# A change to a kernel

A Trainium2 kernel in raw Bass. Each change is traced through the code before it is run; then its result is given, and at the end why.

## The inputs

From the reference program:

~~~python
kernel_name = 'mk_dlrm_tower_d1_rec_r8_bd5c98'
~~~

The reference program's inputs, by name, type and shape:

~~~text
dense_ctx: float32 [2048, 16]
ids: int32 [2048, 26]
tbl_0: float32 [125000, 32]
tbl_1: float32 [1250, 32]
tbl_2: float32 [125000, 32]
tbl_3: float32 [12500, 32]
tbl_4: float32 [1250, 32]
tbl_5: float32 [125000, 32]
tbl_6: float32 [12500, 32]
tbl_7: float32 [12500, 32]
tbl_8: float32 [12500, 32]
tbl_9: float32 [1000, 32]
tbl_10: float32 [12500, 32]
tbl_11: float32 [1250, 32]
tbl_12: float32 [1000, 32]
tbl_13: float32 [12500, 32]
tbl_14: float32 [1250, 32]
tbl_15: float32 [125000, 32]
tbl_16: float32 [1000, 32]
tbl_17: float32 [1000, 32]
tbl_18: float32 [1250, 32]
tbl_19: float32 [1250, 32]
tbl_20: float32 [125000, 32]
tbl_21: float32 [1250, 32]
tbl_22: float32 [1250, 32]
tbl_23: float32 [1000, 32]
tbl_24: float32 [125000, 32]
tbl_25: float32 [1250, 32]
W_top1: float32 [272, 512]
b_top1: float32 [512]
W_top2: float32 [512, 256]
b_top2: float32 [256]
W_top3: float32 [256, 1]
L0_rec_W1: float32 [128, 26, 26]
L0_rec_b1: float32 [128]
L0_rec_W2: float32 [128, 128, 26]
L0_rec_b2: float32 [128]
~~~

## The kernel

This version passes the check below. Parts that the changes do not touch are left out, as marked.

~~~python
import concourse.bass as bass
from concourse import mybir
from contextlib import ExitStack
F32 = mybir.dt.float32
ALU = mybir.AluOpType
ACT = mybir.ActivationFunctionType
F16 = mybir.dt.float16
BF16 = mybir.dt.bfloat16
P = 128
TOKENS, FIELDS, EMB, DENSE = 2048, 26, 32, 16
H1, H2, TOP1, TOP2 = 128, 128, 512, 256
TILES = TOKENS // P
# ... lines 13 to 15 left out
G = P // EMB
STEPS = P // G
HALF = STEPS // 2
HALVES = 2 * TILES_PER_BLOCK
BANK_STEPS = 4
BANKS_PER_HALF = HALF // BANK_STEPS
BANKS_PER_TILE = 2 * BANKS_PER_HALF
BANKS_PER_BLOCK = TILES_PER_BLOCK * BANKS_PER_TILE
# ... lines 24 to 29 left out
PER8, PER10 = 8, 10
SMALL_PARTS = ROWS8 // PER8
assert SMALL_PARTS * PER10 == ROWS10
SMALL_BLOCKS8, SMALL_BLOCKS10 = N8 * PER8, N10 * PER10
SMALL_CHUNKS = SMALL_BLOCKS8 + SMALL_BLOCKS10
SPLITS = 3
LAST_BLOCK = BLOCKS - 1
NA, NB_, NC = 8, 9, 9
A0, B0, C0 = 0, 8, 17
assert NB_ == NC and NA == 8
OFF_BC = [2 * sum(NB_ - x for x in range(d)) for d in range(NB_)]
WITHIN_BC = NB_ * (NB_ + 1)
OFF_A = [WITHIN_BC + sum(NA - x for x in range(d)) for d in range(NA)]
WITHIN = WITHIN_BC + NA * (NA + 1) // 2
CROSS = NA * NB_
MIXED = NA + NB_
FIRST = WITHIN + 1
SECOND = CROSS + MIXED
COLS = FIRST + SECOND
ONE = FIELDS
FIELDS1 = FIELDS + 1
SECOND_FROM = 4
SECOND_FIELDS = FIELDS1 - SECOND_FROM
# ... lines 53 to 55 left out
ROW_C = ROW_B + NB_ * WID_B
# ... lines 57 to 66 left out
FOLD = CROSS // SHARES
FULL = SECOND + FOLD
ROWS2 = max(GRAM, ALL2, FULL)
assert FOLD * SHARES == CROSS and ROWS2 <= P
DENSE_PAIRS = [(a, b) for a in range(SPLITS) for b in range(SPLITS) if a + b < 2 * SPLITS - 2]
# ... lines 72 to 75 left out
def build(nc, dense, ids, tables, w_top1, w_top2, w1, w2, vectors, ids_small, rows_small, out):
    ctx = ExitStack()
    with ctx:
        def sb(name, shape, dt=F32):
            return ctx.enter_context(nc.sbuf_tensor(name, shape, dt))
        def sem(name):
            return ctx.enter_context(nc.semaphore(name))
        ids_all = sb("ids_all", [P, TILES, FIELDS], mybir.dt.int32)
        rows = [sb(f"rows{i}", [P, FIELDS * EMB]) for i in range(2)]
        raw = sb("raw", [P, STEPS, FIELDS])
        sums_flat = sb("sums", [P, FIELDS1 * W])
        sums = sums_flat[:, :].rearrange("p (j c) -> p j c", c=W)
        pairs = [sb(f"pairs{i}", [P, HALF, COLS])[:, :, :] for i in range(2)]
        diag = [sb(f"diag{i}", [P, HALF, FIELDS1, G])[:, :, :, :] for i in range(2)]
        def onehots_in(flat, at):
            eight = flat[0:SMALL_PARTS, at:at + SMALL_BLOCKS8 * P // 2].bitcast(BF16).rearrange(
                "p (a f n) -> p a f n", a=PER8, n=P)
            at += SMALL_BLOCKS8 * P // 2
            ten = flat[0:SMALL_PARTS, at:at + SMALL_BLOCKS10 * P // 2].bitcast(BF16).rearrange(
                "p (a f n) -> p a f n", a=PER10, n=P)
            return eight, ten
        trip1 = sb("trip1", [P, FIELDS1, BLOCK])
        trip2 = sb("trip2", [P, KEPT, BLOCK])
        first_onehots = onehots_in(trip1[:, :, :].rearrange("p j n -> p (j n)"), 0)
        second_onehots = onehots_in(pairs[1].rearrange("p t c -> p (t c)"), 0)
        later_onehots = onehots_in(sums_flat, 0)
        small_parts = sb("small_parts", [SMALL_PARTS, SMALL_CHUNKS, SPLITS, EMB], BF16)
        ids_int = sb("ids_int", [P, NSMALL * P], mybir.dt.int32)
        ids_half = [sb(f"ids_half{i}", [SMALL_PARTS, NSMALL * P], F16) for i in range(2)]
        early = pairs[0].rearrange("p t c -> p (t c)")
        small_rows = early[:, 0:SMALL_CHUNKS * EMB]
        dense_rows = early[:, SMALL_CHUNKS * EMB:SMALL_CHUNKS * EMB + TILES * DENSE].rearrange(
            "p (t d) -> p t d", d=DENSE)
        early = trip2[:, :, :].rearrange("p j n -> p (j n)")
        dense_parts = early[:, 0:TOKENS // 2].bitcast(BF16).rearrange("p (t s d) -> p t s d", s=STACK, d=DENSE)
        at = TOKENS // 2
        top1_dense = early[0:DENSE, at:at + TOP1]
        at += TOP1
        top_parts = early[0:DENSE, at:at + SPLITS * TOP1 // 2].bitcast(BF16).rearrange("p (s n) -> p s n", n=TOP1)
        weights1 = sb("weights1", [P, FIELDS1, P])
# ... lines 116 to 118 left out
        identity = sb("identity", [P, P])
# ... lines 120 to 127 left out
        late = sb("late", [P, max(FIELDS1 * FIRST, 8 * BLOCK)])
# ... lines 129 to 131 left out
        wide1 = late[:, 0:FIELDS1 * FIRST].rearrange("p (j c) -> p j c", c=FIRST)
# ... lines 133 to 139 left out
        row_int = sb("row_int", [P, PER8 + PER10], mybir.dt.int32)
        row_of = sb("row_of", [P, PER8 + PER10])
        acc_first = [ctx.enter_context(nc.psum_tensor(f"acc_first{i}", [P, 512], F32)) for i in range(2)]
        acc_second = [ctx.enter_context(nc.psum_tensor(f"acc_second{i}", [P, 512], F32)) for i in range(2)]
        acc_z = ctx.enter_context(nc.psum_tensor("acc_z", [P, 512], F32))
        acc_look = ctx.enter_context(nc.psum_tensor("acc_look", [P, 512], F32))
        acc_mlp = [ctx.enter_context(nc.psum_tensor(f"acc_mlp{i}", [P, 512], F32)) for i in range(2)]
        ring = [acc_z, acc_look] + acc_mlp
        ids_loaded = sem("ids_loaded")
        w1_loaded = sem("w1_loaded")
# ... lines 150 to 155 stand in the diff
        identity_ready = sem("identity_ready")
        identity_ones = sem("identity_ones")
        identity_b_ready = sem("identity_b_ready")
        consts_ready = sem("consts_ready")
        pair_w_ready = sem("pair_w_ready")
        pair_w_raw = sem("pair_w_raw")
        ring_filled = sem("ring_filled")
        ring_emptied = sem("ring_emptied")
# ... lines 164 to 169 left out
        top_split = sem("top_split")
# ... lines 171 to 173 left out
        raw_ready = sem("raw_ready")
        half_ready = sem("half_ready")
        triples_done = sem("triples_done")
# ... lines 177 to 179 left out
        small_rows_loaded = sem("small_rows_loaded")
        small_split = sem("small_split")
# ... lines 182 to 194 left out
        wide1_jobs = [range(j, min(j + 4, FIELDS1)) for j in range(0, FIELDS1, 4)]
# ... lines 196 to 199 left out
        WIDE2_FROM = WIDE1_FROM + len(wide1_jobs)
        JOBS = WIDE2_FROM + len(wide2_jobs)
        CROSS_AFTER, PAIRS_AFTER = 1, 2
        FIRST_RESULTS = 4
        EARLY_AFTER = {1: 4, 3: 5, 5: 6}
        MLP_AFTER = {3: 0, 4: 1, 5: 2, 6: 3, BANKS_PER_TILE - 1: 4}
        LATE_RESULT = 5
        TRIPLES_FIRST = FIELDS // 2
# ... lines 208 to 218 stand in the diff
        assert NA // 2 + PIECES == PER8 and TENS_BY[-1] == PER10
        HALF_STEPS = G + 1 + NB_ + NA + PIECES
        def pair_column(l0, d):
            return OFF_A[d] if l0 == A0 else OFF_BC[d] + (NC - d) * (l0 == C0)
        def pair_run(c0, num, row, wid, n, d):
            return sums[:, c0:c0 + num, row + d:row + d + (wid + 1) * (n - d - 1) + 1:wid + 1]
        def through(i, q, each, more=0):
            return i * (TILES_PER_BLOCK * each) + (q * each + more)
        def columns(q):
            q %= TILES_PER_BLOCK
            return slice(P * q, P * (q + 1))
        def columns_first(q):
            q %= TILES_PER_BLOCK
            return slice(BLOCK + P * q, BLOCK + P * (q + 1))
        def wait_for(eng, semaphore, value):
            if not isinstance(value, int) or value > 0:
                eng.wait_ge(semaphore, value)
        block = ctx.enter_context(nc.Block())
        @block.sync
        def _(sp):
            def load_ids(k):
                sp.dma_start(ids_int[:, :], ids_small[k:k + 1, :].broadcast_to([P, NSMALL * P])
                             ).then_inc(ids_int_loaded, 16)
            def load_w2(n):
                lo, hi = W2_PARTS[n:n + 2]
                sp.dma_start(w2_t[:, lo:hi, :], w2[:, lo:hi, :]).then_inc(w2_loaded[n], 16)
            sp.dma_start(ids_all[:, :, :], ids).then_inc(ids_loaded, 16)
            sp.dma_start(w1_rows, w1.rearrange("i l m -> i (l m)")).then_inc(w1_loaded, 16)
            sp.dma_start(vecs[:, :], vectors).then_inc(vecs_loaded, 16)
            sp.dma_start(dense_rows, dense).then_inc(dense_loaded, 16)
            load_ids(0)
            load_w2(0)
            sp.dma_start(small_rows, rows_small).then_inc(small_rows_loaded, 16)
            for n in range(1, len(W2_PARTS) - 1):
                load_w2(n)
            sp.dma_start(top1_dense, w_top1[H1 + H2:H1 + H2 + DENSE, :]).then_inc(small_loaded, 16)
            sp.dma_start(top1[:, :, :], w_top1[0:H1 + H2, :].rearrange("(m p) n -> p m n", p=P)).then_inc(
                small_loaded, 16)
            sp.dma_start(top2[:, :, :], w_top2.rearrange("(m p) n -> p m n", p=P)).then_inc(small_loaded, 16)
# ... lines 258 to 264 stand in the diff
            load_ids(3)
            def store_y(t):
                sp.wait_ge(mlp_copied, (t + 1) * RESULTS)
                sp.dma_start(out.rearrange("n o -> o n")[:, P * t:P * (t + 1)],
                             y_now[:, columns(t)]).then_inc(y_stored, 16)
            for t in range(TILES):
                cols = columns(t)
                sp.wait_ge(triples_copied, 2 * BANKS_PER_TILE * (t + 1))
                for n in range(FOLDED if t < TILES - 1 else 0):
                    for x in range(SHARES):
                        sp.dma_start(trip2[SECOND:FULL, SHARES * n + x, cols],
                                     trip2[FOLD * x:FOLD * (x + 1), UNFOLDED + n, cols]).then_inc(folded, 16)
                for c in range(GRAM_FIELDS):
                    sp.dma_start(gram[MIXED * c:MIXED * (c + 1), cols],
                                 trip2[CROSS:SECOND, c, cols]).then_inc(gram_ready, 16)
                for c in range(NC - GRAM_FIELDS):
                    sp.dma_start(trip2[SECOND + MIXED * c:SECOND + MIXED * (c + 1), NC, cols],
                                 trip2[CROSS:SECOND, GRAM_FIELDS + c, cols]).then_inc(gram_ready, 16)
                if t + 4 <= TILES:
                    sp.wait_ge(ids_half_ready, t + 4)
# ... lines 285 to 288 left out
            sp.wait_ge(y_stored, 16 * TILES)
        @block.gpsimd
        def _(pool):
            nc.gpsimd.memset(identity[:, :], 1.0).then_inc(identity_ones, 1)
            pool.wait_ge(identity_ones, 1)
            nc.gpsimd.affine_select(out=identity[:, :], in_=identity[:, :], compare_op=ALU.is_equal,
                                    fill=0.0, base=0, pattern=[[-1, P]],
                                    channel_multiplier=1).then_inc(identity_ready, 1)
            for at, per in ((0, PER8), (PER8, PER10)):
# ... lines 298 to 300 left out
            for t in range(TILES):
                wait_for(pool, rows_free, t - 1)
                for f in range(LARGE):
                    nc.gpsimd.indirect_dma_start(
                        out=rows[t % 2][:, EMB * f:EMB * (f + 1)], out_offset=None, in_=tables[f],
# ... lines 306 to 308 left out
        def _(dve):
            def set_ones(n):
                for h in (n, n + 1):
                    nc.vector.memset(pairs[h][:, :, WITHIN:FIRST], 1.0).then_inc(ones_ready, 1)
# ... lines 313 to 318 left out
            nc.vector.tensor_copy(identity_b[:, :], identity[:, :]).then_inc(identity_b_ready, 1)
# ... lines 320 to 322 left out
            for l0, n, wid, at in ((A0, NA, FIELDS, 0), (B0, NB_, WID_B, ROW_B), (C0, NC, NC, ROW_C)):
                m0 = FIELDS - wid
                nc.vector.tensor_tensor(
                    pair_w[:, at:at + n * wid].rearrange("p (l m) -> p l m", m=wid),
# ... lines 327 to 330 left out
            for l0, n, wid, at in ((A0, NA, FIELDS, 0), (B0, NB_, WID_B, ROW_B), (C0, NC, NC, ROW_C)):
                first = l0 * (FIELDS + 1)
                nc.vector.tensor_copy(pair_w[:, at:at + (wid + 1) * (n - 1) + 1:wid + 1],
# ... lines 334 to 344 left out
            def add_wide1(groups):
                for second in (False, True):
                    for l0, n, row, wid, others in groups:
                        for c0, num, base, per_l, lo, by in others:
                            for d in range(n - second):
# ... lines 350 to 352 left out
                                dst = wide1[:, c0:c0 + num, at:at + n - e]
                                step(nc.vector.tensor_tensor(
                                    dst, dst if second else pair_run(c0, num, row, wid, n, e),
                                    strided(first, W + per_l, n - e, lo, num, by), ALU.add))
                    settle()
            def make_wide1(parts):
                if A0 in parts:
                    dve.wait_ge(pair_w_ready, 4)
                    step(nc.vector.tensor_copy(sums[:, ONE, :], pair_w[:, :]))
                    dve.wait_ge(ring_emptied, SUMS_FROM + C0)
                    settle()
                    add_wide1((
                        (A0, NA, 0, FIELDS, [(B0, NB_, 0, FIELDS, B0, 1)]),
                        (B0, NB_, ROW_B, WID_B, [(A0, NA, B0, 1, 0, FIELDS)]),
                    ))
                if C0 in parts:
                    dve.wait_ge(ring_emptied, SUMS_FROM + FIELDS)
                    step(nc.vector.tensor_copy(wide1[:, :, WITHIN], sums[:, :, PAIRS]))
                    add_wide1((
                        (A0, NA, 0, FIELDS, [(C0, NC, 0, FIELDS, C0, 1)]),
                        (B0, NB_, ROW_B, WID_B, [(C0, NC, ROW_B, WID_B, NB_, 1)]),
                        (C0, NC, ROW_C, NC, [(A0, NA, C0, 1, 0, FIELDS), (B0, NB_, ROW_B + NB_, 1, 0, WID_B)]),
                    ))
                    dve.sem_inc(wide_ready, 1)
            def make_wide2():
                dve.wait_ge(wide2_cleared, 1)
                by_c = wide2[:, 0:NC, 0:CROSS].rearrange("p c (a b) -> p c a b", b=NB_)
                rows_a = sums[:, :, 0:ROW_B].rearrange("p j (l m) -> p j l m", m=FIELDS)
                rows_b = sums[:, :, ROW_B:ROW_C].rearrange("p j (l m) -> p j l m", m=WID_B)
                for c in range(NC):
                    step(nc.vector.tensor_tensor(
                        by_c[:, c], rows_a[:, C0 + c, :, B0:C0],
                        rows_a[:, B0:C0, :, C0 + c].rearrange("p b a -> p a b"), ALU.add))
                w_a = pair_w[:, 0:ROW_B].rearrange("p (l m) -> p l m", m=FIELDS)
                w_b = pair_w[:, ROW_B:ROW_C].rearrange("p (l m) -> p l m", m=WID_B)
                step(nc.vector.tensor_copy(wide2[:, ONE1, 0:CROSS].rearrange("p (a b) -> p a b", b=NB_),
                                           w_a[:, :, B0:C0]))
                for c0, num, dst in (
                    (0, GRAM_FIELDS, wide2[:, SLOT_GRAM, 0:GRAM].rearrange("p (c l) -> p c l", l=MIXED)),
                    (GRAM_FIELDS, NC - GRAM_FIELDS, wide2[:, ONE1, SECOND:ALL2].rearrange("p (c l) -> p c l", l=MIXED)),
                ):
                    step(nc.vector.tensor_copy(dst[:, :, 0:NA],
                                               w_a[:, :, C0 + c0:C0 + c0 + num].rearrange("p l c -> p c l")))
                    step(nc.vector.tensor_copy(dst[:, :, NA:MIXED],
                                               w_b[:, :, NB_ + c0:NB_ + c0 + num].rearrange("p l c -> p c l")))
                settle()
                for c in range(NC):
                    step(nc.vector.tensor_tensor(
                        by_c[:, c], by_c[:, c], rows_b[:, 0:NA, :, NB_ + c], ALU.add))
                settle()
                for n in range(FOLDED):
                    step(nc.vector.tensor_copy(
                        wide2[:, SHARES * n:SHARES * (n + 1), SECOND:FULL],
# ... lines 406 to 421 stand in the diff
                for a in range(SPLITS):
                    num = sum(pair[0] == a for pair in DENSE_PAIRS)
                    nc.vector.tensor_copy(dense_parts[:, :, at:at + num, :],
                                          dense_rows.unsqueeze(2).broadcast_to([P, TILES, num, DENSE])
                                          ).then_inc(dense_split, 1)
                    dve.wait_ge(dense_split, 2 * a + 1)
                    if a < SPLITS - 1:
                        nc.vector.tensor_tensor(dense_rows, dense_rows, dense_parts[:, :, at, :],
# ... lines 430 to 444 stand in the diff
                if a == 0 and onehots is later_onehots:
                    wait_for(dve, look_done, through(i, q, 2, 2 * more - 1))
                nc.vector.tensor_scalar(
                    onehots[0][:, a].rearrange("p f n -> p (f n)"), ids_half[buf][:, 0:N8 * P],
                    row_of[0:SMALL_PARTS, a:a + 1], None, ALU.is_equal).then_inc(onehot_ready, 1)
            def find_ten(i, q, more, buf, a, onehots=later_onehots):
                if a == 0 and onehots is later_onehots:
                    wait_for(dve, look_done, through(i, q, 2, 2 * more))
                nc.vector.tensor_scalar(
                    onehots[1][:, a].rearrange("p f n -> p (f n)"), ids_half[buf][:, N8 * P:NSMALL * P],
                    row_of[0:SMALL_PARTS, PER8 + a:PER8 + a + 1], None, ALU.is_equal).then_inc(onehot_ready, 1)
            def find_rows(i, q, more, buf, onehots=later_onehots):
                await_ids(i, q, more)
                for a in range(PER8):
                    find_eight(i, q, more, buf, a, onehots)
                for a in range(PER10):
                    find_ten(i, q, more, buf, a, onehots)
            def add_parts(i, q, more, buf, group, acc=acc_look):
                f, num = ((LARGE, N8), (LARGE + N8, N10))[group]
                dve.wait_ge(look_done, through(i, q, 2, 2 * more + group + 1))
                nc.vector.tensor_reduce(
# ... lines 466 to 472 stand in the diff
                nc.vector.transpose(raw[:, :, :].rearrange("p t f -> p f t"),
                                    rows[q % 2][:, :].rearrange("p (f t) -> p f t", t=EMB)
# ... lines 475 to 482 stand in the diff
                    x = raw[:, HALF * h:HALF * (h + 1), :]
                    bc = x[:, :, B0:FIELDS].rearrange("p t (s l) -> p t s l", s=2)
# ... lines 485 to 491 stand in the diff
                    for d in range(NB_):
# ... lines 493 to 498 stand in the diff
                        nc.vector.tensor_tensor(
                            dst[:, :, OFF_A[d]:OFF_A[d] + NA - d],
                            x[:, :, A0:B0 - d], x[:, :, A0 + d:B0], ALU.mult).then_inc(half_ready, 1)
                        if find and d % 2 == 1:
                            if h == 0:
                                find_eight(i, q, 2, q % 2, d // 2)
                            else:
                                find_ten(i, q, 2, q % 2, d // 2)
                    for n in range(PIECES):
                        at = slice(HALF // PIECES * n, HALF // PIECES * (n + 1))
                        nc.vector.tensor_tensor(
                            dst[:, at, FIRST:FIRST + CROSS].rearrange("p t (a b) -> p t a b", b=NB_),
                            x[:, at, A0:B0].unsqueeze(3).broadcast_to([P, HALF // PIECES, NA, NB_]),
                            x[:, at, B0:C0].unsqueeze(2).broadcast_to([P, HALF // PIECES, NA, NB_]),
                            ALU.mult).then_inc(half_ready, 1)
                        if find and h == 0:
                            find_eight(i, q, 2, q % 2, NA // 2 + n)
# ... lines 516 to 529 stand in the diff
            set_ones(0)
# ... lines 531 to 542 stand in the diff
            product_tile(LAST_BLOCK, 0, find=False)
            product_tile(LAST_BLOCK, 1, look=False, find=False)
        @block.tensor
        def _(pe):
            pe.wait_ge(identity_ready, 1)
            def take_bank(n):
                if n >= len(ring):
                    pe.wait_ge(ring_emptied, n - len(ring) + 1)
                return ring[n % len(ring)]
            def look_up(i, q, more, group):
                num, per, first = ((N8, PER8, 0), (N10, PER10, SMALL_BLOCKS8))[group]
                pe.wait_ge(onehot_ready, through(i, q, ONEHOTS, more * ONEHOTS + (PER8 if group == 0 else ONEHOTS)))
                wait_for(pe, look_added, through(i, q, 2, 2 * more + group))
                for f in range(num):
                    at = SPLITS * EMB * f
                    for a in range(per):
                        ins = nc.tensor.matmul(
                            acc_look[:, at:at + SPLITS * EMB], later_onehots[group][:, a, f, :],
                            small_parts[:, first + per * f + a].rearrange("p s k -> p (s k)"),
                            start=(a == 0), stop=(a == per - 1))
# ... lines 563 to 569 stand in the diff
                    for a in range(per):
                        ins = nc.tensor.matmul(
                            (acc_first, acc_second)[group][k][:, at:at + SPLITS * EMB],
                            (first_onehots, second_onehots)[k][group][:, a, f, :],
# ... lines 574 to 579 stand in the diff
                if j in W2_PARTS:
                    pe.wait_ge(w2_loaded[W2_PARTS.index(j)], 16)
                nc.tensor.matmul(bank[:, 0:W], w2_t[:, j, :], pair_w[:, :], start=True, stop=True).then_inc(
                    ring_filled, 1)
                if j in LOOK_EARLY:
                    look_up_early(LOOK_EARLY.index(j), 0)
                    look_up_early(LOOK_EARLY.index(j), 1)
            def first_weights_by_feature():
                pe.wait_ge(wide_ready, 1)
                pe.wait_ge(wide_own, OWN_COPIES)
                for n, job in enumerate(wide1_jobs):
                    bank = take_bank(WIDE1_FROM + n)
                    for x, j in enumerate(job):
                        ins = nc.tensor.transpose(bank[0:FIRST, P * x:P * (x + 1)], wide1[:, j, :], identity[:, :])
                    ins.then_inc(ring_filled, 1)
            def second_weights_by_feature():
                pe.wait_ge(wide_ready, 2)
                pe.wait_ge(ring_emptied, WIDE2_FROM)
                for n, job in enumerate(wide2_jobs):
                    bank = take_bank(WIDE2_FROM + n)
                    for x, j in enumerate(job):
                        ins = nc.tensor.transpose(bank[0:ROWS2, P * x:P * (x + 1)], wide2[:, j, :], identity[:, :])
                    ins.then_inc(ring_filled, 1)
                pe.wait_ge(small_loaded, 16 * SMALL_LOADS)
            def dense_by_feature():
                pe.wait_ge(dense_split, 2 * SPLITS - 1)
                pe.wait_ge(identity_b_ready, 1)
                for n, job in enumerate(dense_jobs):
                    pe.wait_ge(ring_emptied, DENSE_FROM + max(n - 1, 0))
                    for x, t in enumerate(job):
                        ins = nc.tensor.matmul(acc_mlp[n % 2][:, P * x:P * (x + 1)],
                                               dense_parts[:, t, :, :].rearrange("p s d -> p (s d)"),
                                               identity_b[:, :], start=True, stop=True)
                    ins.then_inc(ring_filled, 1)
            def triple_banks(i, n):
                half, s = divmod(n, BANKS_PER_HALF)
                if s == 0:
                    pe.wait_ge(half_ready, i * (HALVES * HALF_STEPS) + HALF_STEPS * (half + 1))
                wait_for(pe, triples_copied, i * (2 * BANKS_PER_BLOCK) + 2 * (n - 1) - 1)
                for x in range(BANK_STEPS):
                    t = BANK_STEPS * s + x
                    ins = nc.tensor.matmul(
                        acc_first[n % 2][0:FIRST, FIELDS1 * G * x:FIELDS1 * G * (x + 1)],
                        pairs[half % 2][:, t, 0:FIRST],
                        diag[half % 2][:, t, :, :].rearrange("p j g -> p (j g)"), start=True, stop=True)
                ins.then_inc(triples_done, 1)
                wait_for(pe, triples_copied, i * (2 * BANKS_PER_BLOCK) + 2 * (n - 1))
                for x in range(BANK_STEPS):
                    t = BANK_STEPS * s + x
                    ins = nc.tensor.matmul(
                        acc_second[n % 2][0:SECOND, SECOND_FIELDS * G * x:SECOND_FIELDS * G * (x + 1)],
                        pairs[half % 2][:, t, FIRST:COLS],
                        diag[half % 2][:, t, SECOND_FROM:FIELDS1, :].rearrange("p j g -> p (j g)"),
                        start=True, stop=True)
                ins.then_inc(triples_done, 1)
            def sum_triples(i, q, lo, hi):
                cols = columns(q)
                if lo == 0:
                    pe.wait_ge(triples_copied, through(i, q + 1, 2 * BANKS_PER_TILE))
                    wait_for(pe, z_copied, through(i, q, 2))
                for j in range(lo, hi):
                    nc.tensor.matmul(acc_z[:, cols], weights1[0:FIRST, j, :], trip1[0:FIRST, j, cols],
# ... lines 642 to 649 left out
            def sum_cross_unfolded():
                cols = columns(-1)
                for c in range(NC):
                    ins = nc.tensor.matmul(acc_z[:, cols], weights2[0:CROSS, c, :], trip2[0:CROSS, c, cols],
                                           start=False, stop=(c == NC - 1))
                ins.then_inc(z_done, 1)
            def sum_pairs(i, q):
# ... lines 657 to 659 left out
                nc.tensor.matmul(acc_z[:, columns_first(q)], weights1[0:FIRST, ONE, :], trip1[0:FIRST, ONE, cols],
# ... lines 661 to 665 left out
            def mlp_result(i, q, r):
# ... lines 667 to 670 left out
                if r < RES1:
# ... lines 672 to 674 left out
                    chunk = slice(P * r, P * (r + 1))
# ... lines 676 to 691 left out
            def tile(i, q, look=True):
                for n in range(BANKS_PER_TILE):
                    triple_banks(i, BANKS_PER_TILE * q + n)
                    if look and n in (LOOK8_AFTER, LOOK10_AFTER):
                        look_up(i, q, 2, int(n == LOOK10_AFTER))
                    if n == CROSS_AFTER:
                        sum_cross(i, q - 1)
                    if n == PAIRS_AFTER:
                        sum_pairs(i, q - 1)
                    if n in MLP_AFTER:
                        mlp_result(i, q - 1, MLP_AFTER[n])
                sum_triples(i, q, 0, TRIPLES_FIRST)
                mlp_result(i, q - 1, LATE_RESULT)
                sum_triples(i, q, TRIPLES_FIRST, FIELDS)
                mlp_result(i, q - 1, RESULTS - 1)
            def first_tile():
                for n in range(BANKS_PER_TILE):
                    triple_banks(0, n)
                first_weights_by_feature()
                pe.wait_ge(ring_emptied, WIDE2_FROM)
                sum_triples(0, 0, 0, FIELDS)
                second_weights_by_feature()
                pe.wait_ge(ring_emptied, JOBS)
                look_up(0, 2, 0, 0)
                sum_cross(0, 0)
                sum_pairs(0, 0)
                pe.wait_ge(dense_w_loaded, 16 * STACK)
                for r in range(FIRST_RESULTS):
                    mlp_result(0, 0, r)
            def second_tile():
                for n in range(BANKS_PER_TILE):
                    triple_banks(0, BANKS_PER_TILE + n)
                    if n == LOOK8_AFTER:
                        look_up(0, 2, 0, 1)
                    if n in EARLY_AFTER:
                        mlp_result(0, 0, EARLY_AFTER[n])
                    if n == BANKS_PER_TILE - 2:
                        look_up(0, 3, 0, 0)
                sum_triples(0, 1, 0, FIELDS)
                look_up(0, 3, 0, 1)
            dense_by_feature()
            first_tile()
            second_tile()
# ... lines 735 to 737 left out
            for q in range(TILES_PER_BLOCK):
                tile(LAST_BLOCK, q, look=False)
# ... lines 740 to 742 left out
                mlp_result(BLOCKS, -1, r)
        @block.scalar
        def _(act):
            def filled(n):
                act.wait_ge(ring_filled, n + 1)
                return ring[n % len(ring)]
            def convert_ids(i, q, more):
                buf = (q + more) % 2
# ... lines 751 to 756 stand in the diff
                               zero_one[:, 0:1].broadcast_to([P, HALF * FIELDS1 * G])).then_inc(diag_cleared, 1)
            act.wait_ge(diag_cleared, 2)
            for h in range(2):
                for g in range(G):
                    lanes = slice(EMB * g, EMB * (g + 1))
                    nc.scalar.copy(diag[h][lanes, :, ONE, g],
                                   zero_one[lanes, 1:2].broadcast_to([EMB, HALF])).then_inc(diag_ones, 1)
            convert_ids(0, 0, 0)
            act.wait_ge(pair_w_ready, 4)
            nc.scalar.copy(wide2[:, :, :].rearrange("p c r -> p (c r)"),
                           zero_one[:, 0:1].broadcast_to([P, SLOTS * ROWS2])).then_inc(wide2_cleared, 1)
# ... lines 768 to 773 stand in the diff
                for n, job in enumerate(wide1_jobs):
                    bank = filled(WIDE1_FROM + n)
                    nc.scalar.copy(weights1[0:FIRST, job[0]:job[-1] + 1, :],
                                   bank[0:FIRST, 0:P * len(job)].rearrange("p (j h) -> p j h", h=P)
                                   ).then_inc(ring_emptied, 1)
            def second_weights_by_feature():
                for n, job in enumerate(wide2_jobs):
                    bank = filled(WIDE2_FROM + n)
                    nc.scalar.copy(weights2[0:ROWS2, job[0]:job[-1] + 1, :],
                                   bank[0:ROWS2, 0:P * len(job)].rearrange("p (j h) -> p j h", h=P)
                                   ).then_inc(ring_emptied, 1)
                act.wait_ge(small_loaded, 16 * SMALL_LOADS)
            def dense_by_feature():
                for n in range(len(dense_jobs)):
                    act.wait_ge(ring_filled, DENSE_FROM + n + 1)
                    nc.scalar.copy(dense_t[:, 4 * P * n:4 * P * (n + 1)], acc_mlp[n % 2][:, :]).then_inc(ring_emptied, 1)
# ... lines 790 to 792 left out
            def own_weights(d):
                for l0, n, row, wid in ((A0, NA, 0, FIELDS), (B0, NB_, ROW_B, WID_B), (C0, NC, ROW_C, NC)):
                    if d < n:
                        at = pair_column(l0, d)
                        for c0, num in ((l0, n), (ONE, 1)):
                            nc.scalar.copy(wide1[:, c0:c0 + num, at:at + n - d],
                                           pair_run(c0, num, row, wid, n, d)).then_inc(wide_own, 1)
            def copy_triples(i, n):
                q, first = divmod(n, BANKS_PER_TILE)
                if first == 0:
                    wait_for(act, z_done, through(i, q, 2, -2))
                act.wait_ge(triples_done, i * (2 * BANKS_PER_BLOCK) + (2 * n + 1))
                tokens = slice(BANK_STEPS * G * n, BANK_STEPS * G * (n + 1))
                nc.scalar.copy(
                    trip1[0:FIRST, :, tokens].rearrange("p j (t g) -> p t j g", g=G),
                    acc_first[n % 2][0:FIRST, 0:BANK_STEPS * FIELDS1 * G].rearrange(
                        "p (t j g) -> p t j g", j=FIELDS1, g=G)).then_inc(triples_copied, 1)
                act.wait_ge(triples_done, i * (2 * BANKS_PER_BLOCK) + (2 * n + 2))
                nc.scalar.copy(
                    trip2[0:SECOND, :, tokens].rearrange("p j (t g) -> p t j g", g=G),
                    acc_second[n % 2][0:SECOND, 0:BANK_STEPS * SECOND_FIELDS * G].rearrange(
                        "p (t j g) -> p t j g", j=SECOND_FIELDS, g=G)[:, :, SECOND_FIELDS - KEPT:SECOND_FIELDS, :]
# ... lines 815 to 820 left out
            def copy_first_sum(i, q):
                cols = columns(q)
                act.wait_ge(z_done, through(i, q, 2, 2))
                nc.scalar.copy(z[:, 0, cols], acc_z[:, columns_first(q)]).then_inc(z_copied, 1)
            def copy_result(i, q, r):
# ... lines 826 to 834 left out
                else:
                    wait_for(act, y_stored, through(i, q, 16))
                    ins = nc.scalar.copy(y_now[:, cols], acc_mlp[r % 2][0:1, cols])
                ins.then_inc(mlp_copied, 1)
            def tile(i, q, look=True):
                for n in range(BANKS_PER_TILE):
                    if look and n == IDS_AFTER:
                        convert_ids(i, q, 3)
                    copy_triples(i, BANKS_PER_TILE * q + n)
                    if n == CROSS_AFTER:
                        copy_second_sum(i, q - 1)
                    if n == PAIRS_AFTER:
                        copy_first_sum(i, q - 1)
                    if n in MLP_AFTER:
                        copy_result(i, q - 1, MLP_AFTER[n])
# ... lines 850 to 869 stand in the diff
                copy_triples(0, BANKS_PER_TILE + n)
                if n in EARLY_AFTER:
                    copy_result(0, 0, EARLY_AFTER[n])
            with act.Fori(1, LAST_BLOCK) as i:
                for q in range(TILES_PER_BLOCK):
                    tile(i, q)
            for q in range(TILES_PER_BLOCK):
                tile(LAST_BLOCK, q, look=False)
# ... lines 878 to 883 left out
def kernel(**inputs):
# ... lines 885 to 892 left out
    laid["ids"] = ids.reshape(TILES, STEPS, G, FIELDS).transpose(2, 1, 0, 3).reshape(P, TILES, FIELDS)
# ... lines 894 to 901 left out
    by_lane = ids.reshape(TILES, STEPS, G, FIELDS).transpose(0, 3, 2, 1).reshape(TILES, FIELDS, P)
    small = by_lane[:, LARGE:].reshape(TILES, NSMALL * P)
    laid["ids_small"] = _np.concatenate([small, _np.zeros_like(small[:1])])
    small = _np.concatenate([given[f"tbl_{f}"].reshape(SMALL_PARTS, -1) for f in TABLES8 + TABLES10], axis=1)
    laid["rows_small"] = _np.concatenate([small, _np.zeros_like(small[:P - SMALL_PARTS])])
# ... lines 907 to 918 left out
~~~

## The check

Each version is built for the chip and then run in the instruction-level simulator with its race detector on. The run must end, and the outputs must be finite and agree with the reference within bounds. A version can fail by a data race, a semaphore race, a deadlock, NaN or inf, wrong values, a read of memory that it has not written, or a refusal by the build. The simulator fills memory that was never written with NaN and refuses most reads of bytes that still belong to an earlier tile. The race detector takes semaphore waits and drains, with what follows from them, as order. Queue order serves between TensorE's matmuls and transposes, except in the row-tile case below; on another engine it does not order a compute instruction's write after an earlier compute instruction's read, whatever the distance. It also counts as data races, when nothing orders them, two engines on one PSUM bank and 32-partition quadrant, reads included; two matmuls from different row tiles of one tiling mode into one bank and quadrant; and two Pool instructions in which different Q7 cores both read or both write the same 16 partitions, the cores being counted from each operand's start partition. A wait on an engine's compute instruction covers its earlier compute instructions. Most reads of SBUF or PSUM bytes last written under another tensor's name are refused, padding included.

## Change 1, to the kernel above

~~~diff
--- before.py
+++ after.py
@@ -150,6 +150,9 @@
         vecs_loaded = sem("vecs_loaded")
         diag_cleared = sem("diag_cleared")
         diag_ones = sem("diag_ones")
+        diag_early = sem("diag_early")
+        small_cast = sem("small_cast")
+        top_cast = sem("top_cast")
         w2_loaded = [sem(f"w2_loaded{i}") for i in range(len(W2_PARTS) - 1)]
         dense_loaded = sem("dense_loaded")
         small_loaded = sem("small_loaded")
@@ -208,11 +211,13 @@
         LOOK8_AFTER, LOOK10_AFTER = 2, 5
         IDS_AFTER = 3
         ONEHOTS = PER8 + PER10
+        WARM_FULL = 9
         RES1, RES2 = TOP1 // P, TOP2 // P
         RESULTS = RES1 + RES2 + 1
         SMALL_LOADS = 3
-        LOOK_EARLY = (14, 17)
+        LOOK_EARLY = (14, 15)
         IDS_FIRST = 8
+        SMALL_CASTS, TOP_CASTS = (5, 8, 14), (18, 20, 22)
         OWN_COPIES = 2 * (NA + NB_ + NC)
         PIECES = 4
         TENS_BY = (4, 6, 8, 9, 10)
@@ -258,7 +263,7 @@
             for k in (1, 2):
                 sp.wait_ge(ids_half_ready, k)
                 load_ids(k)
-            sp.wait_ge(top_split, 2 * SPLITS - 1)
+            sp.wait_ge(top_cast, SPLITS)
             for n, (_a, b) in enumerate(DENSE_PAIRS):
                 sp.dma_start(dense_w[DENSE * n:DENSE * (n + 1), :], top_parts[:, b, :]).then_inc(dense_w_loaded, 16)
             sp.wait_ge(ids_half_ready, 3)
@@ -406,16 +411,10 @@
                         wide2[:, UNFOLDED + n, 0:CROSS].rearrange("p (x r) -> p x r", r=FOLD)))
                 settle()
                 nc.vector.tensor_scalar(bias[:, :], vecs[:, VEC_B2:VEC_B2 + 1], float(EMB), None, ALU.mult).then_inc(wide_ready, 1)
-            def split_small():
-                dve.wait_ge(small_rows_loaded, 16)
+            def split_small(n):
                 left = small_rows[0:SMALL_PARTS].rearrange("p (x k) -> p x k", k=EMB)
-                for n in range(SPLITS):
-                    nc.vector.tensor_copy(small_parts[:, :, n, :], left).then_inc(small_split, 1)
-                    dve.wait_ge(small_split, 2 * n + 1)
-                    if n < SPLITS - 1:
-                        nc.vector.tensor_tensor(left, left, small_parts[:, :, n, :],
-                                                ALU.subtract).then_inc(small_split, 1)
-                        dve.wait_ge(small_split, 2 * n + 2)
+                dve.wait_ge(small_cast, n + 1)
+                nc.vector.tensor_tensor(left, left, small_parts[:, :, n, :], ALU.subtract).then_inc(small_split, 1)
             def split_dense():
                 dve.wait_ge(dense_loaded, 16)
                 at = 0
@@ -430,15 +429,10 @@
                                                 ALU.subtract).then_inc(dense_split, 1)
                         dve.wait_ge(dense_split, 2 * a + 2)
                     at += num
-            def split_top():
-                dve.wait_ge(small_loaded, 16 * SMALL_LOADS)
-                for b in range(SPLITS):
-                    nc.vector.tensor_copy(top_parts[:, b, :], top1_dense).then_inc(top_split, 1)
-                    dve.wait_ge(top_split, 2 * b + 1)
-                    if b < SPLITS - 1:
-                        nc.vector.tensor_tensor(top1_dense, top1_dense, top_parts[:, b, :],
-                                                ALU.subtract).then_inc(top_split, 1)
-                        dve.wait_ge(top_split, 2 * b + 2)
+            def split_top(b):
+                dve.wait_ge(top_cast, b + 1)
+                nc.vector.tensor_tensor(top1_dense, top1_dense, top_parts[:, b, :],
+                                        ALU.subtract).then_inc(top_split, 1)
             def await_ids(i, q, more):
                 dve.wait_ge(ids_half_ready, through(i, q, 1, more + 1))
             def find_eight(i, q, more, buf, a, onehots=later_onehots):
@@ -466,7 +460,7 @@
                     rows[buf][:, EMB * f:EMB * (f + num)].rearrange("p (f k) -> p f k", k=EMB),
                     acc[:, 0:num * SPLITS * EMB].rearrange("p (f s k) -> p f k s", s=SPLITS, k=EMB),
                     mybir.AxisListType.X, ALU.add).then_inc(look_added, 1)
-            def product_tile(i, q, look=True, find=True, late_look=False):
+            def product_tile(i, q, look=True, find=True, late_look=False, early=False):
                 dve.wait_ge(gathered[q], i * (16 * LARGE) + 16 * LARGE)
                 dve.wait_ge(look_added, through(i, q, 2, 2))
                 wait_for(dve, half_ready, i * (HALVES * HALF_STEPS) + 2 * q * HALF_STEPS)
@@ -475,8 +469,6 @@
                                     ).then_inc(raw_ready, 1)
                 dve.wait_ge(raw_ready, i * TILES_PER_BLOCK + (q + 1))
                 dve.sem_inc(rows_free, 1)
-                if look and not late_look:
-                    add_parts(i, q, 1, (q + 1) % 2, 0)
                 for h in range(2):
                     if look and h == 1:
                         add_parts(i, q, 1, (q + 1) % 2, int(not late_look))
@@ -485,7 +477,7 @@
                     half = 2 * q + h
                     dst = pairs[half % 2]
                     wait_for(dve, triples_done, i * (2 * BANKS_PER_BLOCK) + 2 * BANKS_PER_HALF * (half - 1))
-                    for g in range(G):
+                    for g in range(0 if early else G):
                         lanes = slice(EMB * g, EMB * (g + 1))
                         nc.vector.tensor_copy(diag[half % 2][lanes, :, 0:FIELDS, g], x[lanes]).then_inc(half_ready, 1)
                     nc.vector.tensor_copy(dst[:, :, FIRST + CROSS:COLS], x[:, :, A0:C0]).then_inc(half_ready, 1)
@@ -493,6 +485,8 @@
                         nc.vector.tensor_tensor(
                             dst[:, :, OFF_BC[d]:OFF_BC[d] + 2 * (NB_ - d)].rearrange("p t (s l) -> p t s l", s=2),
                             bc[:, :, :, 0:NB_ - d], bc[:, :, :, d:NB_], ALU.mult).then_inc(half_ready, 1)
+                    if look and not late_look and h == 0:
+                        add_parts(i, q, 1, (q + 1) % 2, 0)
                     if find and h == 0:
                         await_ids(i, q, 2)
                     for d in range(NA):
@@ -516,14 +510,23 @@
                         if find and h == 1:
                             for a in range(TENS_BY[n], TENS_BY[n + 1]):
                                 find_ten(i, q, 2, q % 2, a)
+                    if early:
+                        dve.wait_ge(diag_early, G * (half + 1))
+                        dve.sem_inc(half_ready, G)
                 if look and late_look:
                     add_parts(i, q, 1, (q + 1) % 2, 1)
             split_dense()
             dve.wait_ge(row_of_ready, 1)
             find_rows(0, 0, 0, 0, first_onehots)
-            split_small()
-            find_rows(0, 1, 0, 1, second_onehots)
-            split_top()
+            split_small(0)
+            await_ids(0, 1, 0)
+            for a in range(PER8):
+                find_eight(0, 1, 0, 1, a, second_onehots)
+            split_small(1)
+            for a in range(PER10):
+                find_ten(0, 1, 0, 1, a, second_onehots)
+            split_top(0)
+            split_top(1)
             for k in range(2):
                 for group in range(2):
                     add_parts(0, k, 0, k, group, (acc_first, acc_second)[group][k])
@@ -531,12 +534,12 @@
             make_wide1((A0, B0))
             dve.wait_ge(diag_cleared, 2)
             dve.wait_ge(diag_ones, 2 * G)
-            product_tile(0, 0, look=False, find=False)
+            product_tile(0, 0, look=False, find=False, early=True)
             make_wide1((C0,))
             make_wide2()
             dve.wait_ge(wide_own, OWN_COPIES)
             find_rows(0, 2, 0, 0)
-            product_tile(0, 1, late_look=True)
+            product_tile(0, 1, late_look=True, early=True)
             with dve.Fori(1, LAST_BLOCK) as i:
                 for q in range(TILES_PER_BLOCK):
                     product_tile(i, q)
@@ -563,7 +566,7 @@
                 ins.then_inc(look_done, 1)
             def look_up_early(k, group):
                 num, per, first = ((N8, PER8, 0), (N10, PER10, SMALL_BLOCKS8))[group]
-                pe.wait_ge(small_split, 2 * SPLITS - 1)
+                pe.wait_ge(small_cast, SPLITS)
                 pe.wait_ge(onehot_ready, k * ONEHOTS + (PER8 if group == 0 else ONEHOTS))
                 for f in range(num):
                     at = SPLITS * EMB * f
@@ -574,6 +577,18 @@
                             small_parts[:, first + per * f + a].rearrange("p s k -> p (s k)"),
                             start=(a == 0), stop=(a == per - 1))
                 ins.then_inc(look_done, 1)
+            def warm_up():
+                banks = acc_first + acc_second
+                for n in range(WARM_FULL):
+                    nc.tensor.matmul(banks[n % 4][:, 0:P], identity[:, :], identity[:, :], start=True, stop=True)
+                for parts in (2, 4, 1):
+                    wid = P // parts
+                    for x in range(BANK_STEPS):
+                        for c in range(parts):
+                            nc.tensor.matmul(banks[x % 4][wid * c:wid * (c + 1), 0:FIELDS1 * G],
+                                             identity[:, wid * c:wid * (c + 1)], identity[:, 0:FIELDS1 * G],
+                                             start=True, stop=True)
+            warm_up()
             pe.wait_ge(pair_w_ready, 4)
             for j in range(FIELDS):
                 bank = take_bank(SUMS_FROM + j)
@@ -751,6 +766,26 @@
                 act.wait_ge(ids_int_loaded, through(i, q, 16, 16 * more + 16))
                 wait_for(act, onehot_ready, through(i, q, ONEHOTS, ONEHOTS * (more - 1)))
                 nc.scalar.copy(ids_half[buf][:, :], ids_int[0:SMALL_PARTS, :]).then_inc(ids_half_ready, 1)
+            def cast_small(n):
+                if n == 0:
+                    act.wait_ge(small_rows_loaded, 16)
+                else:
+                    act.wait_ge(small_split, n)
+                nc.scalar.copy(small_parts[:, :, n, :],
+                               small_rows[0:SMALL_PARTS].rearrange("p (x k) -> p x k", k=EMB)).then_inc(small_cast, 1)
+            def cast_top(b):
+                if b == 0:
+                    act.wait_ge(small_loaded, 16 * SMALL_LOADS)
+                else:
+                    act.wait_ge(top_split, b)
+                nc.scalar.copy(top_parts[:, b, :], top1_dense).then_inc(top_cast, 1)
+            def early_diag(q, h):
+                act.wait_ge(raw_ready, q + 1)
+                wait_for(act, triples_done, 2 * BANKS_PER_HALF * (2 * q + h - 1))
+                for g in range(G):
+                    lanes = slice(EMB * g, EMB * (g + 1))
+                    nc.scalar.copy(diag[h][lanes, :, 0:FIELDS, g],
+                                   raw[lanes, HALF * h:HALF * (h + 1), :]).then_inc(diag_early, 1)
             act.wait_ge(consts_ready, 2)
             for h in range(2):
                 nc.scalar.copy(diag[h].rearrange("p t j g -> p (t j g)"),
@@ -768,6 +803,10 @@
             for j in range(FIELDS):
                 if j == IDS_FIRST:
                     convert_ids(0, 1, 0)
+                if j in SMALL_CASTS:
+                    cast_small(SMALL_CASTS.index(j))
+                if j in TOP_CASTS:
+                    cast_top(TOP_CASTS.index(j))
                 bank = filled(SUMS_FROM + j)
                 nc.scalar.copy(sums[:, j, :], bank[:, 0:W]).then_inc(ring_emptied, 1)
             def first_weights_by_feature():
@@ -850,20 +889,25 @@
                 copy_result(i, q - 1, LATE_RESULT)
                 copy_result(i, q - 1, RESULTS - 1)
             dense_by_feature()
+            act.wait_ge(diag_ones, 2 * G)
+            for h in range(2):
+                early_diag(0, h)
             convert_ids(0, 2, 0)
             await_sums()
-            for d in range(NB_):
-                own_weights(d)
+            own_weights(0)
             act.wait_ge(dense_w_loaded, 16 * STACK)
             for n in range(BANKS_PER_TILE):
+                own_weights(n + 1)
                 copy_triples(0, n)
             convert_ids(0, 3, 0)
             first_weights_by_feature()
+            early_diag(1, 0)
             second_weights_by_feature()
             copy_second_sum(0, 0)
             copy_first_sum(0, 0)
             for r in range(FIRST_RESULTS):
                 copy_result(0, 0, r)
+            early_diag(1, 1)
             for n in range(BANKS_PER_TILE):
                 if n == IDS_AFTER:
                     convert_ids(0, 4, 0)
~~~

### Trace

1. Hunks in order.
 - Semaphores `diag_early`, `small_cast` and `top_cast` are added.
 - Constants: `WARM_FULL = 9`, `LOOK_EARLY = (14, 15)`, `SMALL_CASTS = (5, 8, 14)`, `TOP_CASTS = (18, 20, 22)`.
 - SP waits `top_cast >= 3` before the `dense_w` DMAs.
 - `split_small(n)` and `split_top(b)` keep only the subtract; the casts go to ScalarE.
 - `product_tile` gains `early`, skipping four diag copies per half and issuing `sem_inc(half_ready, G)`. The group 0 `add_parts` moves behind the first product loop.
 - The DVE prologue interleaves splits and finds.
 - PE: `look_up_early` waits `small_cast`; `warm_up` writes the four acc banks.
 - ACT: `cast_small`, `cast_top` and `early_diag` are added; `own_weights` is spread through the first copy loop.

2. Small split: are hand-offs and counts closed? `cast_small(0)` waits the DMA and gives `small_cast` 1. `split_small(0)` waits 1 and gives `small_split` 1. `cast_small(1)` waits 1 and gives 2. `split_small(1)` waits 2 and gives `small_split` 2. `cast_small(2)` waits 2 and gives 3. Each in-place subtract follows the cast that read the old value, and each cast follows the subtract. PE waits `small_cast >= 3`, so all parts are written. The ACT outputs are bf16 in SBUF, and ScalarE converts there.

3. Who overwrites `small_rows` in `pairs[0]`? `set_ones(0)` and `product_tile` do, on DVE. `add_parts` waits `look_done`, which PE raises after `small_cast >= 3`, so the last ACT read is covered.

4. Top split: the same chain with `top_cast` 1, 2, 3 and `top_split` 1, 2. SP's wait on 3 covers all three casts. `act.wait_ge(dense_w_loaded, 16 * STACK)` still stands before `copy_triples` overwrites `trip2`.

5. Can the prologue lock?
 - ACT at j=5 needs only the rows DMA. At j=8 it runs `convert_ids(0, 1, 0)` before `cast_small(1)`; DVE's `await_ids(0, 1, 0)` needs that conversion and stands after `split_small(0)`.
 - At j=14 ACT waits `small_split` 2, and DVE gets there after eight finds and `small_cast` 2.
 - PE after j=14 waits `small_cast` 3 and `onehot_ready` 8 and 18. ACT issues the third cast before `filled(14)`, needing only banks up to 13.
 - PE after j=15 waits 26 and 36, both raised before `split_top(0)`.
 - ACT at j=18 needs `small_loaded` 48, from SP DMAs issued before SP's id waits. No cycle appears.

6. `warm_up`: identity is complete because `pe.wait_ge(identity_ready, 1)` stands first. Outputs are 128 or FIELDS1*G = 108 fp32 columns, within one bank. Output starts are 0/64, then 0/32/64/96, then 0, which fit widths 64, 32 and 128. K is 128 throughout, so there is one row tile. Overlapping writes are all PE and `start=True`; the Trainium skill's TensorE page says matmuls start and complete in program order. The first reader, `add_parts`, comes after the look-ups rewrite those columns.

7. `early_diag` for tile 0: HALF is 16, BANKS_PER_HALF 4. The waits on `triples_done` are -8 and 0, so they are skipped; the buffers are fresh. `diag_cleared >= 2` and `diag_ones >= 8` are waited before the writes. `raw_ready >= 1` covers the source. Shapes match: [32, 16, 26] on both sides, starts at multiples of 32.

8. Tile 1: `early_diag(1, 0)` waits `raw_ready` 2 and `triples_done` 8, exactly the banks of half 0, which used `diag[0]`. `early_diag(1, 1)` waits 16, which covers half 1. DVE waits `diag_early` 4, 8, 12, 16, so no ACT read of `raw` is open when the next tile transposes.

9. Is the `half_ready` total right? HALF_STEPS = 4+1+9+8+4 = 26. An early half gives 1+9+8+4 = 22 plus `sem_inc` 4.

10. Can PE's wait for 26 be met early? `sem_inc` is a sequencer instruction, which waits only for dispatch. The first one may fire with half 0's last products in flight, yet 26 then still needs all 22 completions. Could half 1's `sem_inc` stand in for four of them? It is issued behind 22 more DVE instructions. The VectorE queue is 8 deep and strict FIFO, so half 0 has finished when that `sem_inc` is reached. The chip is safe; a checker that gave sequencer increments no program order could object. The same holds at 78 against half 3's increment.

11. Does the ACT order lock around tile 0? `early_diag(0, h)` waits `raw_ready` 1. DVE reaches it after `make_wide1((A0, B0))`, whose sums ACT already copied, and after `look_added` 2. `own_weights(0)` plus `own_weights(n + 1)` for n=0..7 gives d=0..8, all nine, so `wide_own` reaches OWN_COPIES. The last needs only `copy_triples(0, 6)`, hence both halves of tile 0 on DVE, which precede DVE's `wide_own` wait. `find_rows(0, 2, 0, 0)` overwrites `sums` only after that wait.

12. Tile 1 liveness: DVE half 2 needs `diag_early` 12, placed after ACT `first_weights_by_feature`, whose PE side needs `wide_ready` 1 and `wide_own`, both earlier. Half 3 needs 16, placed after `copy_result(0, 0, 3)`. Those come from PE's `first_tile`, which waits on half 1 at most. DVE's h=1 `add_parts` needs `look_done` 5, from `look_up(0, 2, 0, 0)` in `first_tile`. PE bank n=2 of `second_tile` then needs `look_added` 5, given there. `find_ten` needs `look_done` 6, given by that look-up. This runs through.

13. The moved `add_parts`, middle tile q: PE in tile q-1 at n=5 waits `look_added` 2q+3, now raised inside DVE half 2q. That half first waits `triples_done` 8(2q-1), which is banks 0 to 3 of tile q-1, issued before n=5. So it proceeds. `find_eight` follows the add and waits `look_done` 2q+3, which the add already needed. The small columns of `rows` are still read only after `look_added`.

14. In left-out lines lie `settle`, `await_sums` and part of the `late` layout; nothing printed contradicts them.

15. Weighing: no printed line leads to a race, a cycle or a wrong value. The riskiest new access is PE's read of ACT-written `diag`, closed by `dve.wait_ge(diag_early, G * (half + 1))` before `sem_inc(half_ready, G)`. What remains is how the checker treats that bare increment mixed with engine increments. The forecast is a pass, with a semaphore race as the leading alternative.

Verdict before the run: it passes the check (chance of passing: 75 in 100).

### Result

The version failed with a semaphore race.

~~~text
SemaphoreRace: DVE (I-1550) increments semaphore 134:half_ready from 48 to 52 and is not ordered after PE (I-2319)'s wait for it >= 26, which can be met by DVE (I-1503) (incremented it to 1), DVE (I-1504) (incremented it to 2), DVE (I-1505) (incremented it to 3), DVE (I-1506) (incremented it to 4), DVE (I-1507) (incremented it to 5), DVE (I-1508) (incremented it to 6), DVE (I-1509) (incremented it to 7), DVE (I-1510) (incremented it to 8), DVE (I-1511) (incremented it to 9), DVE (I-1512) (incremented it to 10), DVE (I-1513) (incremented it to 11), DVE (I-1514) (incremented it to 12), DVE (I-1515) (incremented it to 13), DVE (I-1516) (incremented it to 14), DVE (I-1517) (incremented it to 15), DVE (I-1518) (incremented it to 16), DVE (I-1519) (incremented it to 17), DVE (I-1520) (incremented it to 18), DVE (I-1521) (incremented it to 19), DVE (I-1522) (incremented it to 20), DVE (I-1523) 
~~~

## Trying a fix

Step 10 describes this: DVE's 48-to-52 increment is half 1's `sem_inc(half_ready, G)`, PE's `>= 26` half 0's wait, whose list is cut after 22. Queue depth supplies no order; every early bare increment needs DVE's wait for the 22 products before it, also at 78.

~~~diff
--- before.py
+++ after.py
@@ -513,4 +513,5 @@
                     if early:
                         dve.wait_ge(diag_early, G * (half + 1))
+                        dve.wait_ge(half_ready, HALF_STEPS * (half + 1) - G)
                         dve.sem_inc(half_ready, G)
                 if look and late_look:
~~~

The added waits are for 22, 48, 74 and 100, each reached by earlier DVE work alone, so no cycle arises. Each bare increment then follows every increment that PE's preceding wait counted, and the totals stay 26 per half. A miscount would hang DVE, but the message's 48 confirms the arithmetic. What remains is a second fault that the first one hid, in the new casts or warm-up writes; a pass is likely. Chance of passing: 88 in 100.

The patched version passed the check.

The run confirms that the added wait ends the race; the patched version was not run on a chip. One wait at 48 would do, so 22, 74 and 100 add unneeded order. "also at 78" is false: half 3's `find_ten` waits `look_done` 6, raised after PE's wait for 78. "cut after 22" misreads: the last count printed is 20. "A miscount would hang DVE" holds only for one too high.

## Why change 1 failed

By the detector's rule for a wait for at least a count, an increment that the wait did not count, if it can stand in for ones that it counted, must come after the wait or after the increments it counted. An increment attached to a DVE instruction keeps completion order; a bare one has only dispatch behind it, unless a wait or an explicit drain before it covers the earlier instructions. Before the change, four diag copies per half carried those counts with `.then_inc(half_ready, 1)`.

On a chip, the Trainium skill's PSUM page says a sequencer instruction waits only for dispatch. But its tensor engine page gives VectorE an 8-deep strict FIFO queue. With 22 instructions before I-1550, half 0 must be finished. So only the checker objects, by that argument; not run.

The trace in hindsight. Step 10 reached the place and left it open: "The chip is safe; a checker that gave sequencer increments no program order could object." Its only ground for order was queue depth, and it did not test that ground against the stated check. The stated check counts "semaphore waits and drains, with what follows from them", and depth is neither.

The printed code showed the gap. Half 1 of `product_tile(0, 0, look=False, find=False, early=True)` has only the `diag_early` wait, and `early_diag(0, 1)` waits on nothing that PE raises after its wait for 26. Step 15's "no printed line leads to a race, a cycle or a wrong value" is false for this check, and it ranked the race below a pass.

Step 10's remark on 78 is false. Half 3's `triples_done` 16 does come from banks before PE's wait for 78, but `find_ten(0, 1, 2, 1, 0)` in half 3 waits `look_done` 6. PE raises that in `look_up(0, 2, 0, 1)`, after bank n=2 of `second_tile`, as step 12 had noted for the look-up. Half 3's bare increment follows that DVE wait and is ordered even without the patch.

To carry over. When engine-attached increments are replaced by a bare `sem_inc` on a shared counter, ask of every increment that a consumer's wait did not count whether it is ordered after that wait, or after the increments which that wait counted; queue depth is not such an order for this checker.
